# Loop split of the sync engine's layer-0 schedule: which steps are unrolled, and the weight loads, scratch DMAs and row clearing issued from them

A Trainium2 kernel in raw Bass, reviewed for correctness before it was run.

## The reference

~~~python
import numpy as np
import jax
import jax.numpy as jnp
def _softmax(x, axis=-1):
    return jax.nn.softmax(x, axis=axis)
def _gelu(x):
    return jax.nn.gelu(x, approximate=True)
def _silu(x):
    return jax.nn.silu(x)
def _sigmoid(x):
    return jax.nn.sigmoid(x)
def _layernorm(x, axis=-1, eps=1e-05):
    m = jnp.mean(x, axis=axis, keepdims=True)
    v = jnp.var(x, axis=axis, keepdims=True)
    return (x - m) / jnp.sqrt(v + eps)
def _scatter_add(tgt, idx, src, axis=0):
    return tgt.at[idx].add(src)
def _segment_sum(src, seg, n):
    return jax.ops.segment_sum(src, seg, n)
kernel_name = 'mk_xattn_ffn_d2_seqx_r8_a79cae'
def setup_inputs(seed: int=0):
    np.random.seed(seed)
    _w = jnp.asarray
    def _rec_inputs():
        import jax
        import jax.numpy as jnp
        _rk = jax.random.key(seed)
        x = -0.0002928 + 1 * jax.random.normal(jax.random.fold_in(_rk, 1), (32, 128, 128), jnp.float32)
        _lenS = 128 - jax.random.randint(jax.random.fold_in(_rk, 7), (32,), 0, max(1, 128 // 4) + 1, jnp.int32)
        _lenS2 = 128 - jax.random.randint(jax.random.fold_in(_rk, 8), (32,), 0, max(1, 128 // 4) + 1, jnp.int32)
        _ctx_1024P = jax.random.normal(jax.random.fold_in(_rk, 11), (32, 16, 128), jnp.float32)
        _ctx_1024c = jax.random.dirichlet(jax.random.fold_in(_rk, 511), 0.3 * jnp.ones((16,), jnp.float32), (32, 128))
        _ctx_1024t = jnp.einsum('bsk,bkd->bsd', _ctx_1024c, _ctx_1024P)
        _ctx_1024t = _ctx_1024t * jax.lax.rsqrt(jnp.mean(jnp.square(_ctx_1024t)) + 1e-12) * 0.953939
        ctx_1024 = -1.39393e-06 + 0.999914 * (_ctx_1024t + 0.3 * jax.random.normal(jax.random.fold_in(_rk, 611), (32, 128, 128), jnp.float32))
        _validS = jnp.arange(128)[None, :] < _lenS[:, None]
        _validS2 = jnp.arange(128)[None, :] < _lenS2[:, None]
        _causal = jnp.tril(jnp.ones((128, 128), dtype=bool))
        mask_BxS2_bf1 = jnp.ones((32, 128), dtype=bool)
        mask_BxS_ik0 = jnp.where(jnp.broadcast_to(_validS[:, :], (32, 128)), 0, 1).astype(jnp.int32)
        return (x, ctx_1024, mask_BxS2_bf1, mask_BxS_ik0)
    x, ctx_1024, mask_BxS2_bf1, mask_BxS_ik0 = _rec_inputs()
    def _L0_xattn_setup():
        import jax, jax.numpy as jnp
        import numpy as np
        N_HEADS = 16
        D_MODEL = 128
        HEAD_DIM = D_MODEL // N_HEADS
        MASK_FILL = -100000000.0
        def _split_heads(x):
            B, S, _ = x.shape
            return x.reshape(B, S, N_HEADS, HEAD_DIM).transpose(0, 2, 1, 3)
        key = jax.random.key(seed)
        ks = jax.random.split(key, 12)
        B, L, P = (2, 256, 256)
        s = 1.0 / np.sqrt(D_MODEL).astype(np.float32)
        inp = {'q': jax.random.normal(ks[0], (B, L, D_MODEL), dtype=jnp.float32), 'k': jax.random.normal(ks[1], (B, P, D_MODEL), dtype=jnp.float32), 'v': jax.random.normal(ks[2], (B, P, D_MODEL), dtype=jnp.float32), 'attention_mask': jnp.ones((B, P), dtype=bool), 'Wq': jax.random.normal(ks[3], (D_MODEL, D_MODEL), dtype=jnp.float32) * s, 'bq': jnp.zeros((D_MODEL,), dtype=jnp.float32), 'Wk': jax.random.normal(ks[4], (D_MODEL, D_MODEL), dtype=jnp.float32) * s, 'bk': jnp.zeros((D_MODEL,), dtype=jnp.float32), 'Wv': jax.random.normal(ks[5], (D_MODEL, D_MODEL), dtype=jnp.float32) * s, 'bv': jnp.zeros((D_MODEL,), dtype=jnp.float32), 'Wo': jax.random.normal(ks[6], (D_MODEL, D_MODEL), dtype=jnp.float32) * s, 'bo': jnp.zeros((D_MODEL,), dtype=jnp.float32)}
        return inp
    _L0_xattn_all = _L0_xattn_setup()
    _L0_xattn_in = {k: v for k, v in _L0_xattn_all.items() if k in ('Wq', 'bq', 'Wk', 'bk', 'Wv', 'bv', 'Wo', 'bo')}
    del _L0_xattn_all
    def _L0_ffn_setup():
        import jax, jax.numpy as jnp
        import numpy as np
        TOP_K = 2
        key = jax.random.key(seed)
        k1, k2, k3, k4 = jax.random.split(key, 4)
        B, S, D, E = (4, 256, 128, 8)
        x = jax.random.normal(k1, (B, S, D), dtype=jnp.float32)
        w_gate = jax.random.normal(k2, (D, E), dtype=jnp.float32) * 0.02
        w1 = jax.random.normal(k3, (E, D, 4 * D), dtype=jnp.float32) * 0.02
        w2 = jax.random.normal(k4, (E, 4 * D, D), dtype=jnp.float32) * 0.02
        return {'x': x, 'w_gate': w_gate, 'w1': w1, 'w2': w2}
    _L0_ffn_all = _L0_ffn_setup()
    _L0_ffn_in = {k: v for k, v in _L0_ffn_all.items() if k in ('w_gate', 'w1', 'w2')}
    del _L0_ffn_all
    def _L1_xattn_setup():
        import jax, jax.numpy as jnp
        import numpy as np
        HEADS = 16
        DIM_HEAD = 64
        SCALE = DIM_HEAD ** (-0.5)
        MASK_NEG = 1000000.0
        def _split_heads(t):
            b, n, _ = t.shape
            return t.reshape(b, n, HEADS, DIM_HEAD).transpose(0, 2, 1, 3)
        key = jax.random.key(seed)
        ks = jax.random.split(key, 6)
        B, N, M, D = (2, 256, 256, 128)
        inner = HEADS * DIM_HEAD
        x = jax.random.normal(ks[0], (B, N, D), dtype=jnp.float32)
        context = jax.random.normal(ks[1], (B, M, D), dtype=jnp.float32)
        mask = jax.random.randint(ks[2], (B, N), 0, 2, dtype=jnp.int32)
        Wq = jax.random.normal(ks[3], (D, inner), dtype=jnp.float32) * D ** (-0.5)
        Wkv = jax.random.normal(ks[4], (D, 2 * inner), dtype=jnp.float32) * D ** (-0.5)
        Wout = jax.random.normal(ks[5], (inner, D), dtype=jnp.float32) * inner ** (-0.5)
        bout = jnp.zeros((D,), dtype=jnp.float32)
        return {'x': x, 'context': context, 'mask': mask, 'Wq': Wq, 'Wkv': Wkv, 'Wout': Wout, 'bout': bout}
    _L1_xattn_all = _L1_xattn_setup()
    _L1_xattn_in = {k: v for k, v in _L1_xattn_all.items() if k in ('Wq', 'Wkv', 'Wout', 'bout')}
    del _L1_xattn_all
    def _L1_ffn_setup():
        import jax, jax.numpy as jnp
        import numpy as np
        B, S, D = (4, 256, 128)
        N_EXPERTS, EXPERT_SIZE = (16, 32)
        WIDTH = N_EXPERTS * EXPERT_SIZE
        key = jax.random.key(seed)
        k_x, k_w1, k_w2, k_g = jax.random.split(key, 4)
        x = jax.random.normal(k_x, (B, S, D), dtype=jnp.float32)
        w1 = jax.random.normal(k_w1, (D, WIDTH), dtype=jnp.float32) / np.sqrt(D).astype(np.float32)
        b1 = jnp.zeros((WIDTH,), dtype=jnp.float32)
        w2 = jax.random.normal(k_w2, (WIDTH, D), dtype=jnp.float32) / np.sqrt(WIDTH).astype(np.float32)
        b2 = jnp.zeros((D,), dtype=jnp.float32)
        return {'x': x, 'w1': w1, 'b1': b1, 'w2': w2, 'b2': b2}
    _L1_ffn_all = _L1_ffn_setup()
    _L1_ffn_in = {k: v for k, v in _L1_ffn_all.items() if k in ('w1', 'b1', 'w2', 'b2')}
    del _L1_ffn_all
    return {'x': x, 'ctx_1024': ctx_1024, 'mask_BxS2_bf1': mask_BxS2_bf1, 'mask_BxS_ik0': mask_BxS_ik0, 'L0_xattn_Wq': _L0_xattn_in['Wq'], 'L0_xattn_bq': _L0_xattn_in['bq'], 'L0_xattn_Wk': _L0_xattn_in['Wk'], 'L0_xattn_bk': _L0_xattn_in['bk'], 'L0_xattn_Wv': _L0_xattn_in['Wv'], 'L0_xattn_bv': _L0_xattn_in['bv'], 'L0_xattn_Wo': _L0_xattn_in['Wo'], 'L0_xattn_bo': _L0_xattn_in['bo'], 'L0_ffn_w_gate': _L0_ffn_in['w_gate'], 'L0_ffn_w1': _L0_ffn_in['w1'], 'L0_ffn_w2': _L0_ffn_in['w2'], 'L1_xattn_Wq': _L1_xattn_in['Wq'], 'L1_xattn_Wkv': _L1_xattn_in['Wkv'], 'L1_xattn_Wout': _L1_xattn_in['Wout'], 'L1_xattn_bout': _L1_xattn_in['bout'], 'L1_ffn_w1': _L1_ffn_in['w1'], 'L1_ffn_b1': _L1_ffn_in['b1'], 'L1_ffn_w2': _L1_ffn_in['w2'], 'L1_ffn_b2': _L1_ffn_in['b2']}
def reference(x, ctx_1024, mask_BxS2_bf1, mask_BxS_ik0, L0_xattn_Wq, L0_xattn_bq, L0_xattn_Wk, L0_xattn_bk, L0_xattn_Wv, L0_xattn_bv, L0_xattn_Wo, L0_xattn_bo, L0_ffn_w_gate, L0_ffn_w1, L0_ffn_w2, L1_xattn_Wq, L1_xattn_Wkv, L1_xattn_Wout, L1_xattn_bout, L1_ffn_w1, L1_ffn_b1, L1_ffn_w2, L1_ffn_b2):
    import jax
    import jax.numpy as jnp
    def _L0_xattn_ref(q, k, v, attention_mask, Wq, bq, Wk, bk, Wv, bv, Wo, bo):
        import jax, jax.numpy as jnp
        import numpy as np
        N_HEADS = 16
        D_MODEL = 128
        HEAD_DIM = D_MODEL // N_HEADS
        MASK_FILL = -100000000.0
        def _split_heads(x):
            B, S, _ = x.shape
            return x.reshape(B, S, N_HEADS, HEAD_DIM).transpose(0, 2, 1, 3)
        qm = _split_heads(q @ Wq.T + bq)
        km = _split_heads(k @ Wk.T + bk)
        vm = _split_heads(v @ Wv.T + bv)
        scores = jnp.einsum('bnlh,bnph->bnlp', qm, km) / np.sqrt(HEAD_DIM).astype(np.float32)
        mask = attention_mask[:, None, None, :]
        scores = jnp.where(mask, scores, MASK_FILL)
        attn = jax.nn.softmax(scores, axis=-1)
        out = jnp.einsum('bnlp,bnph->bnlh', attn, vm)
        B, _, L, _ = out.shape
        out = out.transpose(0, 2, 1, 3).reshape(B, L, D_MODEL)
        return out @ Wo.T + bo
    def _L0_ffn_ref(x, w_gate, w1, w2):
        import jax, jax.numpy as jnp
        import numpy as np
        TOP_K = 2
        B, S, D = x.shape
        E = w1.shape[0]
        xt = x.reshape(-1, D)
        T = xt.shape[0]
        logits = xt @ w_gate
        topk_vals, topk_idx = jax.lax.top_k(logits, TOP_K)
        gates = jax.nn.softmax(topk_vals, axis=-1)
        comb = jnp.zeros((T, E), dtype=x.dtype)
        comb = comb.at[jnp.arange(T)[:, None], topk_idx].add(gates)
        out = jnp.zeros_like(xt)
        for e in range(E):
            h = jax.nn.relu(xt @ w1[e])
            y = h @ w2[e]
            out = out + comb[:, e:e + 1] * y
        return out.reshape(B, S, D)
    def _L1_xattn_ref(x, context, mask, Wq, Wkv, Wout, bout):
        import jax, jax.numpy as jnp
        import numpy as np
        HEADS = 16
        DIM_HEAD = 64
        SCALE = DIM_HEAD ** (-0.5)
        MASK_NEG = 1000000.0
        def _split_heads(t):
            b, n, _ = t.shape
            return t.reshape(b, n, HEADS, DIM_HEAD).transpose(0, 2, 1, 3)
        kv = context @ Wkv
        k, v = jnp.split(kv, 2, axis=-1)
        q = x @ Wq
        q, k, v = (_split_heads(q), _split_heads(k), _split_heads(v))
        dots = jnp.einsum('bhnd,bhmd->bhnm', q, k) * SCALE
        dots = dots - (1.0 - mask.astype(jnp.float32))[:, None, :, None] * MASK_NEG
        attn = jax.nn.softmax(dots, axis=-1)
        out = jnp.einsum('bhnm,bhmd->bhnd', attn, v)
        b, h, n, d = out.shape
        out = out.transpose(0, 2, 1, 3).reshape(b, n, h * d)
        return out @ Wout + bout
    def _L1_ffn_ref(x, w1, b1, w2, b2):
        import jax, jax.numpy as jnp
        import numpy as np
        B, S, D = (4, 256, 128)
        N_EXPERTS, EXPERT_SIZE = (16, 32)
        WIDTH = N_EXPERTS * EXPERT_SIZE
        h = jax.nn.relu(jnp.einsum('bsd,dw->bsw', x, w1) + b1)
        return jnp.einsum('bsw,wd->bsd', h, w2) + b2
    x = x + _L0_xattn_ref(_layernorm(x, axis=-1), ctx_1024, ctx_1024, mask_BxS2_bf1, L0_xattn_Wq, L0_xattn_bq, L0_xattn_Wk, L0_xattn_bk, L0_xattn_Wv, L0_xattn_bv, L0_xattn_Wo, L0_xattn_bo)
    x = x + _L0_ffn_ref(_layernorm(x, axis=-1), L0_ffn_w_gate, L0_ffn_w1, L0_ffn_w2)
    x = x + _L1_xattn_ref(_layernorm(x, axis=-1), ctx_1024, mask_BxS_ik0, L1_xattn_Wq, L1_xattn_Wkv, L1_xattn_Wout, L1_xattn_bout)
    x = x + _L1_ffn_ref(_layernorm(x, axis=-1), L1_ffn_w1, L1_ffn_b1, L1_ffn_w2, L1_ffn_b2)
    return x
_drawn_inputs = setup_inputs
def setup_inputs(seed=0):
    import zlib
    import numpy as np
    out = dict(_drawn_inputs(seed))
    spreads = {'L0_xattn_bq': (0.0, 0.391),
     'L0_xattn_bk': (0.0, 0.8),
     'L0_xattn_bv': (0.0, 0.1),
     'L0_xattn_bo': (0.0, 0.1),
     'L1_xattn_bout': (0.0, 0.1),
     'L1_ffn_b1': (0.0, 0.1),
     'L1_ffn_b2': (0.0, 0.1)}
    factors = {}
    for name, (base, spread) in spreads.items():
        noise = np.random.default_rng([zlib.crc32(name.encode()), seed]).standard_normal(out[name].shape)
        drawn = base * np.exp(spread * noise) if base else spread * noise
        out[name] = jnp.asarray(drawn.astype(out[name].dtype))
    for name, factor in factors.items():
        out[name] = (out[name] * factor).astype(out[name].dtype)
    return out
~~~

## The kernel before

This version deadlocked:

~~~text
DeadlockException: Deadlock detected!
simulate(): machine quiescent with 18 timeline(s) still parked — deadlock:
  core 0 I-1087: parked on SemWait { wait: SyncWait { sync_type: semaphore, id: 194, ant_name: Some("rt_var"), wait_mode: sem_ge_imm, wait_value: Some(32), wait_reg: None }, receive_overhead_ns: 35 }
  core 0 I-1089: parked on DeviceAcquire { device: Engine { engine: Pool, component: WAIT_STAGE }, role: OTHER, parts: DeviceParts { mask: 65535, mode: 0 } }
  core 0 I-1890: parked on SemWait { wait: SyncWait { sync_type: semaphore, id: 113, ant_name: Some("l1_tr"), wait_mode: sem_ge_imm, wait_value: Some(1), wait_reg: None }, receive_overhead_ns: 8 }
  core 0 I-1892: parked on DeviceAcquire { device: Engine { engine: Activation, component: WAIT_STAGE }, role: OTHER, parts: DeviceParts { mask: 65535, mode: 0 } }
  core 0 I-1894: parked on DeviceAcquire { device: Engine { engine: Activation, component: WAIT_STAGE }, role: OTHER, parts: DeviceParts { mask: 65535, mode: 0 } }
  core 0 I-1896: parked on DeviceAcquire { device: Engine { engine: Activation, component: WAIT_STAGE }, role: OTHER, parts: DeviceParts { mask: 65535, mode: 0 } }
  core 0 I-1898: parked on DeviceAcquire { device: Engine { engine: Activation, component: WAIT_STAGE }, role: OTHER, parts: DeviceParts { mask: 65535, mode: 0 } }
  core 0 I-1900: parked on DeviceAcquire { device: Engine { engine: Activation, component: WAIT_STAGE }, role: OTHER, parts: DeviceParts { mask: 65535, mode: 0 } }
[cut]
~~~

Parts that the change does not touch are left out, as marked.

~~~python
import concourse.bass as bass
from concourse import mybir
from contextlib import ExitStack
FP32 = mybir.dt.float32
FP32R = mybir.dt.float32r
BF16 = mybir.dt.bfloat16
U8 = mybir.dt.uint8
U32 = mybir.dt.uint32
I32 = mybir.dt.int32
ALU = mybir.AluOpType
ACT = mybir.ActivationFunctionType
AXX = mybir.AxisListType.X
NB = 32
P = 128
NH = 16
G = 4
NU = NH // G
DH0 = P // NH
DH1 = 64
INNER = NH * DH1
PAIRS = INNER // P
NE = 8
HC = 4
REPS = 4
TILE = 2 * P
REGION = NB * P + TILE
MAX_TILES = 2 * NB * P // TILE + NE
EPS = 1e-5
FILL0 = 1e8
FILL1 = 1e6
def bf16_parts(value):
# ... lines 32 to 38 left out
    return parts
def over_steps(engine, step, first, last, ahead, behind=2):
    loop_start = (behind + 1) // 2
    loop_end = (NB - 1 - ahead) // 2
# ... lines 43 to 59 left out
def build(nc, x, ctx_in, mask_keys, mask_queries, wq0, bq0, wk0, bk0, wv0, bv0, wo0, bo0,
          gate_w, moe_w1, moe_w2, wq1, wkv1, wout1, bout1, ffn_w1, ffn_b1, ffn_w2, ffn_b2, out, c_dram, xs, ys):
    ctx = ExitStack()
    with ctx:
        def sb(name, shape, dt=FP32):
            return ctx.enter_context(nc.sbuf_tensor(name, shape, dt))
        def sem(name):
            return ctx.enter_context(nc.semaphore(name))
        ctx.enter_context(nc.allow_non_contiguous_dma(reason="small bias and weight layouts"))
        bank = [ctx.enter_context(nc.psum_tensor(f"bank{i}", [P, 512], FP32)) for i in range(8)]
        S_BANK, T_BANK = bank[0:2], bank[2:4]
# ... lines 71 to 82 left out
        X = sb("X", [P, NB, P])
# ... lines 84 to 100 left out
        YT = sb("YT", [P, 2, NH, P])
        VZ = YT
        qkT = YT[:, 1, :, :].rearrange("p (i k) s -> p i k s", i=2)
        A = sb("A", [P, NH, P])
# ... lines 105 to 111 left out
        fb1 = sb("fb1", [P, HC])
        stats = sb("stats", [P, 3, 6])
        mv = sb("mv", [P, 3, 2])
        veps = sb("veps", [P, 3, 1])
        rstd = sb("rstd", [P, 3, 1])
        XN = sb("XN", [P, 2, P])
        CX = sb("CX", [P, 2, P])
        XCT = sb("XCT", [P, 2, 2, P])
        QF = sb("QF", [P, 2, NU, P])
        HF = sb("HF", [P, 2, NU, P])
        QS = sb("QS", [P, 2, NU, P], FP32R)
        QC, KC, PARTS = QF[:, 0, 0, :], QF[:, 1, 0, :], HF[:, 0, :, :]
        KBD = sb("KBD", [P, 2, NU, G, P], FP32R)
        wide = sb("wide", [P, 2 * 2 * PAIRS, P])
        XK = wide[:, 0:2, :]
        nat1 = wide[:, 2 * PAIRS:, :].rearrange("p (i k) s -> p i (k s)", i=2)
        V1 = wide[:, 0:2 * PAIRS, :].rearrange("p (a k) s -> p a (k s)", a=2).rearrange("p a (h d) -> p a h d", h=NH)
        OT = wide[:, 2 * PAIRS:, :].rearrange("p (a k) s -> p a k s", a=2)
        OT0 = sb("OT0", [P, 2, P])
        RB = sb("RB", [P, P])
        nmx = sb("nmx", [P, 2, NH])
        den = sb("den", [P, 2, NH])
        rden = sb("rden", [P, 2, NH])
        PR = sb("PR", [P, NU, G * P])
        PT = sb("PT", [P, 2, G * P])
        XND = sb("XND", [P, P])
        XDT = sb("XDT", [P, P])
        H = sb("H", [P, 2, HC, P])
        lgs = sb("lgs", [P, NE])
        top8 = sb("top8", [P, 8])
        topi = sb("topi", [P, 8], U32)
        hot1 = sb("hot1", [P, 2, NE])
        chosen = sb("chosen", [P, NE], BF16)
        next_row = sb("next_row", [P, NE])
        place = sb("place", [P, NE])
        picked = sb("picked", [P, 2, NE])
        scat_idx = sb("scat_idx", [P, 2, 2], U32)
        route = [HF[:].rearrange("p a g s -> p (a g s)").rearrange("p (w n e) -> p w n e", w=4, n=NB)[:, w]
                 for w in range(4)]
        topv = sb("topv", [P, 2, NB])
        tope = sb("tope", [P, 2, NB])
        gap = sb("gap", [P, NB])
        egap = sb("egap", [P, NB])
        gate = sb("gate", [P, 2, NB])
        tiles = sb("tiles", [P, 4, NE + 1])
        tile_start = sb("tile_start", [P, NE + 1], I32)
        row_shift = sb("row_shift", [P, NE], I32)
        slot_f = sb("slot_f", [P, 2, NB])
        slot = sb("slot", [P, 2, NB], U32)
        XL, XT, YB = (PR[:, k, 0:TILE].rearrange("p (h s) -> p h s", h=2) for k in range(3))
        gidx = sb("gidx", [P, 2, 2], U32)
        GY = QF[:, 0, :, :].rearrange("p (a i) s -> p a i s", a=2)
        acc = QF[:, 1, 0:2, :]
        ld_bias, ld_mask, ld_w0, ld_w1, ld_ffn = (sem(s) for s in ("ld_bias", "ld_mask", "ld_w0", "ld_w1", "ld_ffn"))
        ld_bqk, ld_gate, ld_nat1, ld_x0, ld_x, ld_w2, ld_mq = (
            sem(s) for s in ("ld_bqk", "ld_gate", "ld_nat1", "ld_x0", "ld_x", "ld_w2", "ld_mq"))
        vz_zeroed, l1_tr, l1_copy, l1_a, l1_done, rows_clear = (
            sem(s) for s in ("vz_zeroed", "l1_tr", "l1_copy", "l1_a", "l1_done", "rows_clear"))
        const_ready, pool_self, dve_self = (sem(s) for s in ("const_ready", "pool_self", "dve_self"))
        set_pe, set_copy, rows_moved, bd_zeroed = (sem(s) for s in ("set_pe", "set_copy", "rows_moved", "bd_zeroed"))
        rows_zeroed = sem("rows_zeroed")
        c_ready, c_stored, c_loaded = (sem(s) for s in ("c_ready", "c_stored", "c_loaded"))
        parts_ready, out_stored = sem("parts_ready"), [sem("out_stored0"), sem("out_stored1")]
        def wait_apart(engine, *counts):
            counts = [(s, v if isinstance(v, int) else engine.to_reg(v)) for s, v in counts]
            engine.wait_ge(const_ready, 1)
            for s, v in counts:
                wait(engine, s, v)
        def names(prefix, words):
            return {w: sem(f"{prefix}_{w}") for w in words.split()}
        common = "stat var veps rstd xn ctx0 ctx1 tr xct "
        a = names("a", common + "kq v0 qc qh ql kc kh kl kw qw vc qs bd s mx e rd rb t pt0 pt1 pv oT rt oN o x")
        c = names("c", common + "v vc y yc s mx e rd nm t pt0 pt1 pv oT o x")
        rt = names("rt", "stat var veps rstd xn kept tr xct lg lgc top8 topi tope hot chosen cnt place next picked slots "
                         "placed sc0 sc1 zeroed tiles final gap egap")
        b = names("b", "xl tr xt h0 h1 hr0 hr1 y0 y1 yc0 yc1 st")
        mix = names("mix", "idx g0 g1 first done")
        d = names("d", "stat var veps rstd xn tr xct h hr y x")
        block = ctx.enter_context(nc.Block())
        x_v = x.rearrange("b s d -> s b d")
        flat_mask = mask_keys.rearrange("b s -> (b s)")
        def norm_dve_stats(dve, s, prev_x, m, p):
            if prev_x is not None:
                wait(dve, prev_x, m + 1)
            nc.vector.bn_stats(stats[:, p, :], X[:, m, :]).then_inc(s["stat"], 1)
            wait_apart(dve, (s["stat"], m + 1), (s["rstd"], m - 1))
            nc.vector.bn_aggr(mv[:, p, :], stats[:, p, :]).then_inc(s["var"], 1)
        def norm_pool(pool, s, m, p):
            p = 2 if s is d or s is rt else p
            wait_apart(pool, (s["var"], m + 1))
            nc.gpsimd.tensor_scalar(veps[:, p, :], mv[:, p, 1:2], EPS, None, ALU.add).then_inc(s["veps"], 1)
            wait(pool, s["veps"], m + 1)
            wait(pool, s["xn"], m if s is d or s is rt else m - 1)
            nc.gpsimd.tensor_tensor(rstd[:, p, :], veps[:, p, :], expo[:], ALU.pow).then_inc(s["rstd"], 1)
        def norm_dve_apply(dve, s, m, p):
            wait(dve, s["rstd"], m + 1)
            wait(dve, s["tr"], m - 1)
            nc.vector.tensor_scalar(XN[:, p, :], X[:, m, :], mv[:, p, 0:1], rstd[:, p, :],
                                    ALU.subtract, ALU.mult).then_inc(s["xn"], 1)
        def norm_alone_stats(dve, s, prev, m):
            wait_apart(dve, (prev, m + 1))
            nc.vector.bn_stats(stats[:, 2, :], X[:, bass.ds(m, 1), :].rearrange("p o d -> p (o d)")).then_inc(s["stat"], 1)
            wait_apart(dve, (s["stat"], m + 1), (s["rstd"], m))
            nc.vector.bn_aggr(mv[:, 2, :], stats[:, 2, :]).then_inc(s["var"], 1)
        def norm_alone_apply(dve, s, m):
            wait(dve, s["rstd"], m + 1)
            wait(dve, s["tr"], m)
            if s is rt:
                wait(dve, s["kept"], m)
            nc.vector.tensor_scalar(XND[:], X[:, bass.ds(m, 1), :].rearrange("p o d -> p (o d)"), mv[:, 2, 0:1],
                                    rstd[:, 2, :], ALU.subtract, ALU.mult).then_inc(s["xn"], 1)
        def load_ctx(sp, s, m, p):
            wait(sp, s["tr"], m - 1)
            sp.dma_start(CX[:, p, :], ctx_in[m]).then_inc(s[f"ctx{p}"], 16)
        def scale_pool(pool, s, m, p, g):
            wait(pool, s["rd"], NU * m + g + 1)
            unit = PR[:, g, :].rearrange("p (j k) -> p j k", j=G)
            nc.gpsimd.tensor_tensor(unit, unit, rden[:, p, G * g:G * g + G].unsqueeze(2).broadcast_to([P, G, P]),
                                    ALU.mult).then_inc(s["nm"], 1)
        def diagonal(p):
            first = VZ[:, p, :, 0:DH0]
            (row, (step, count), inner) = first.ap
            return bass.AP(first.tensor, first.offset, [row, [step + DH0, count], inner])
        def scaled_units(n, p):
            return [(n - 1, 1 - p, NU - 1)] + [(n, p, g) for g in range(NU - 1)]
        def spread(m_parity, operand):
            base = 2 * 4 * P * m_parity + 4 * P * operand
            return ys[base:base + 4 * P, :]
        def slots(n, p):
            q = 1 - p
            return [((n, p, k), (n - 1, q, k + 2) if k < 2 else (n, p, k - 2), (n - 1, q, k + 1) if k < 3 else (n, p, 0))
                    for k in range(NU)]
        @block.sync
        def _(sp):
            for src, i in ((wq0, 0), (wk0, 1)):
                sp.dma_start(nat0[:, i, :], src).then_inc(ld_w0, 16)
            sp.dma_start(X[:, 0:2, :], x_v[:, 0:2, :]).then_inc(ld_x0, 16)
            def early_loads(n):
                if n == -3:
                    for i, src in enumerate((bq0, bk0)):
                        sp.dma_start(bqk[:, i:i + 1], src.unsqueeze(1)).then_inc(ld_bqk, 16)
                    sp.dma_start(mk_bc[:, 0:4 * P], flat_mask[0:4 * P].partition_broadcast(P)).then_inc(ld_mask, 16)
                    sp.dma_start(mk3[:], flat_mask.partition_broadcast(3)).then_inc(ld_mask, 16)
                    for src, i in ((wv0, 2), (wo0, 3)):
                        sp.dma_start(nat0[:, i, :], src).then_inc(ld_w2, 16)
                    for i, src in enumerate((bv0, bo0, bout1, ffn_b2)):
                        sp.dma_start(brow_f[0:1, i, 0, :], src.unsqueeze(0)).then_inc(ld_bias, 16)
                    sp.dma_start(gw[:], gate_w).then_inc(ld_gate, 16)
                if n == -1:
                    sp.wait_ge(const_ready, 1)
                    sp.wait_ge(parts_ready, 1)
                    for r in range(3):
                        sp.dma_start(brow[r:r + 1, :, :], brow_b[0:1, :, r, :]).then_inc(rows_moved, 16)
                    sp.wait_ge(rows_zeroed, 3)
                    sp.dma_start(ys[2 * NB * P:, :].rearrange("(k p) d -> p k d", p=P),
                                 zero[:].unsqueeze(1).broadcast_to([P, 2 * NE, P])).then_inc(rt["zeroed"], 16)
                if n == 0:
                    sp.dma_start(w1[:], moe_w1.rearrange("e d h -> d e h")).then_inc(ld_ffn, 16)
                    sp.dma_start(mq_i[:], mask_queries).then_inc(ld_mq, 16)
                if n == 1:
                    sp.dma_start(w2[:], moe_w2.rearrange("e (c p) d -> p e c d", p=P)).then_inc(ld_ffn, 16)
                if n == 2:
                    sp.dma_start(nat1[:, 0, :], wq1).then_inc(ld_nat1, 16)
                    sp.dma_start(nat1[:, 1, :], wkv1[:, 0:INNER]).then_inc(ld_nat1, 16)
                    sp.dma_start(wv1[:], wkv1[:, INNER:]).then_inc(ld_w1, 16)
                if n == 3:
                    sp.dma_start(wout[:], wout1.rearrange("(c p) d -> p c d", p=P)).then_inc(ld_w1, 16)
                    sp.dma_start(f1[:], ffn_w1).then_inc(ld_ffn, 16)
                    sp.dma_start(f2[:], ffn_w2.rearrange("(c p) d -> p c d", p=P)).then_inc(ld_ffn, 16)
                    sp.dma_start(fb1[:], ffn_b1.rearrange("(c p) -> p c", p=P)).then_inc(ld_ffn, 16)
            def zero_rows(k):
                rows = xs.rearrange("(e r) d -> r e d", e=NE)[bass.ds(k * P, P)]
                sp.dma_start(rows, zero[:].unsqueeze(1).broadcast_to([P, NE, P])).then_inc(rows_clear, 16)
            def step0(n, p):
                if exists(n + 1):
                    m = n + 1
                    if isinstance(n, int) and m < 2:
                        sp.wait_ge(bd_zeroed, m + 1)
                    wait_apart(sp, (a["kw"], 16 * (m + 1)), (a["s"], NU * (m - 1)))
                    for j in range(G):
                        rows = spread(1 - p, 1).rearrange("(g j x) s -> j x g s", g=NU, j=G)[j]
                        sp.dma_start(KBD[32 * j:32 * j + 32, 1 - p, :, j, :].bitcast(FP32), rows).then_inc(a["bd"], 16)
                    wait_apart(sp, (a["qw"], 32 * (m + 1)))
                    sp.dma_start(QS[:, 1 - p, :, :].bitcast(FP32),
                                 spread(1 - p, 0).rearrange("(g x) s -> x g s", g=NU)).then_inc(a["qs"], 16)
                if exists(n + 3):
                    load_ctx(sp, a, n + 3, 1 - p)
                if isinstance(n, int):
                    early_loads(n)
                if exists(n):
                    zero_rows(n)
                if exists(n + 2):
                    m = n + 2
                    wait_apart(sp, (a["kl"], m + 1), (a["bd"], 16 * G * (m - 1)))
                    sp.dma_start(spread(p, 1).rearrange("(c o i) s -> c o i s", o=2, i=2),
                                 PARTS[:, 0:2, :].unsqueeze(1).broadcast_to([P, 2, 2, P])).then_inc(a["kw"], 16)
                    wait_apart(sp, (a["ql"], m + 1), (a["qs"], 16 * (m - 1)))
                    for o in range(2):
                        sp.dma_start(spread(p, 0).rearrange("(c o i) s -> o c i s", o=2, i=2)[o],
                                     PARTS[:, 2 + o, :].unsqueeze(1).broadcast_to([P, 2, P])).then_inc(a["qw"], 16)
            over_steps(sp, step0, -3, NB, 3)
            sp.wait_ge(c_ready, 1)
            sp.dma_start(c_dram, mq_b[:]).then_inc(c_stored, 16)
            sp.wait_ge(c_stored, 16)
            sp.wait_ge(rows_zeroed, 5)
            sp.dma_start(c_rows[0:3, :].rearrange("r (b s) -> r b s", b=NB), c_dram.rearrange("b r s -> r b s")).then_inc(c_loaded, 16)
            sp.wait_ge(rt["tiles"], 1)
            starts = [sp.value_load(tile_start[0:1, e:e + 1], min_val=0, max_val=MAX_TILES) for e in range(NE + 1)]
            sp.wait_ge(rt["sc0"], NB * 16)
            sp.wait_ge(rt["sc1"], NB * 16)
            sp.wait_ge(rt["zeroed"], 16)
            for e in range(NE):
                shift = sp.value_load(row_shift[0:1, e:e + 1], min_val=0, max_val=e * REGION)
                with sp.Fori(starts[e], starts[e + 1]) as t:
                    row = nc.s_assert_within(t * TILE + shift, e * REGION, e * REGION + NB * P)
                    wait_apart(sp, (b["tr"], t))
                    sp.dma_start(XL, xs[bass.ds(row, TILE), :].rearrange("(p h) d -> p h d", h=2)).then_inc(b["xl"], 16)
            total = starts[NE]
            wait_apart(sp, (b["tr"], total))
            sp.dma_start(XL, xs[0:TILE, :].rearrange("(p h) d -> p h d", h=2)).then_inc(b["xl"], 16)
            wait_apart(sp, (b["xl"], total * 16 + 16))
            def step1(n, p):
                if exists(n + 2):
                    load_ctx(sp, c, n + 2, p)
                if exists(n - 2):
                    wait(sp, d["x"], n - 1)
                    sp.dma_start(out[n - 2], acc[:, p, :]).then_inc(out_stored[p], 16)
            over_steps(sp, step1, -2, NB + 1, 3)
            sp.wait_ge(out_stored[0], 8 * NB)
            sp.wait_ge(out_stored[1], 8 * NB)
        @block.gpsimd
        def _(pool):
            nc.gpsimd.memset(ident[:], 0.0).then_inc(pool_self, 1)
            nc.gpsimd.memset(patt[0:1, 3:], 0.0)
            for k in range(3):
                nc.gpsimd.memset(patt[0:1, k:k + 1], bf16_parts(FILL0)[k])
            nc.gpsimd.memset(one1[:], 1.0)
            nc.gpsimd.memset(expo[:], -0.5)
            pool.wait_ge(pool_self, 1)
            nc.gpsimd.affine_select(out=ident[:], in_=ident[:], compare_op=ALU.not_equal, fill=1.0, base=0,
                                    pattern=[[-1, P]], channel_multiplier=1).then_inc(const_ready, 1)
            flat_kbd = KBD[:].rearrange("p a g j s -> p a (g j s)").bitcast(FP32)
            nc.gpsimd.memset(flat_kbd[:, 0, :], 0.0).then_inc(bd_zeroed, 1)
            nc.gpsimd.memset(ones3[:], 0.0).then_inc(pool_self, 1)
            nc.gpsimd.memset(brow[:], 0.0).then_inc(pool_self, 1)
            def late_constants(n):
                if n == -2:
                    pool.wait_ge(pool_self, 3)
                    nc.gpsimd.memset(ones3[0:3, :], 1.0).then_inc(rows_zeroed, 1)
                    nc.gpsimd.memset(mk_rows[:].bitcast(FP32), 0.0).then_inc(rows_zeroed, 1)
                    nc.gpsimd.memset(flat_kbd[:, 1, :], 0.0).then_inc(bd_zeroed, 1)
                    nc.gpsimd.memset(zero[:], 0.0).then_inc(rows_zeroed, 1)
                    nc.gpsimd.iota(iota_e[:], [[1, NE]], base=0, channel_multiplier=0, allow_small_or_imprecise_dtypes=True)
                    nc.gpsimd.iota(iota_t[:], [[TILE, NB - 1]], base=TILE, channel_multiplier=0, allow_small_or_imprecise_dtypes=True)
                    nc.gpsimd.memset(onesb[:], 1.0)
                    nc.gpsimd.memset(upper[:], 1.0).then_inc(pool_self, 1)
                    nc.gpsimd.iota(next_row[:], [[REGION, NE]], base=0, channel_multiplier=0, allow_small_or_imprecise_dtypes=True)
                    nc.gpsimd.iota(region[:], [[REGION, NE]], base=0, channel_multiplier=0, allow_small_or_imprecise_dtypes=True)
                    pool.wait_ge(pool_self, 4)
                    nc.gpsimd.affine_select(out=upper[:], in_=upper[:], compare_op=ALU.is_gt, fill=0.0, base=0,
                                            pattern=[[1, P]], channel_multiplier=-1).then_inc(rows_zeroed, 1)
                if n == 0:
                    nc.gpsimd.memset(ones_row[:].bitcast(FP32), 0.0).then_inc(pool_self, 1)
                    pool.wait_ge(pool_self, 5)
                    nc.gpsimd.memset(ones_row[0:3, :], 1.0)
                    nc.gpsimd.memset(c_rows[:].bitcast(FP32), 0.0).then_inc(rows_zeroed, 1)
            def step0(n, p):
                if exists(n - 1):
                    wait_apart(pool, (a["rd"], n), (a["rt"], n - 1))
                    nc.gpsimd.tensor_copy(RB[:].rearrange("p (h d) -> p h d", h=NH),
                                          rden[:, 1 - p, :].unsqueeze(2).broadcast_to([P, NH, DH0])).then_inc(a["rb"], 1)
                if exists(n - 2):
                    norm_pool(pool, rt, n - 2, p)
                if exists(n + 3):
                    norm_pool(pool, a, n + 3, 1 - p)
                if isinstance(n, int):
                    late_constants(n)
                for k in (1, 2):
                    if exists(n - 4):
                        wait_apart(pool, (rt["placed"], n - 3), (rt["kept"], n - 3), (rows_clear, 16 * (n - 3)))
                        nc.gpsimd.indirect_dma_start(xs, bass.IndirectOffsetOnAxis(scat_idx[:, p, k - 1:k], 0), XK[:, p, :],
                                                     None).then_inc(rt[f"sc{p}"], 16)
                if exists(n - 2):
                    wait_apart(pool, (rt["xn"], n - 1), *([(rt[f"sc{p}"], 2 * loads(n - 4, p))] if exists(n - 4) else []))
                    nc.gpsimd.tensor_copy(XK[:, p, :], XND[:]).then_inc(rt["kept"], 1)
            over_steps(pool, step0, -3, NB + 3, 3, 4)
            pool.wait_ge(rt["tiles"], 1)
            total = pool.value_load(tile_start[0:1, NE:NE + 1], min_val=NE, max_val=MAX_TILES)
            pool.wait_ge(rt["zeroed"], 16)
            with pool.Fori(0, total) as t:
                wait_apart(pool, (b["yc0"], t + 1), (b["yc1"], t + 1))
                pool.dma_start(ys[bass.ds(t * TILE, TILE), :].rearrange("(p h) d -> p h d", h=2), YB).then_inc(b["st"], 16)
            pool.wait_ge(rt["final"], 1)
            wait_apart(pool, (b["st"], total * 16))
            def step1(n, p):
                for k, (m, r, g) in enumerate(scaled_units(n, p)):
                    if exists(m):
                        scale_pool(pool, c, m, r, g)
                    if k == 0 and exists(n - 2):
                        norm_pool(pool, d, n - 2, p)
                    if k == 1 and exists(n + 2):
                        norm_pool(pool, c, n + 2, p)
                    if k == 2 and exists(n + 3):
                        g = n + 3
                        wait_apart(pool, (mix["done"], g - 1))
                        nc.gpsimd.tensor_copy(gidx[:, 1 - p, :].unsqueeze(2), slot[:, :, bass.ds(g, 1)]).then_inc(mix["idx"], 1)
                        wait_apart(pool, (mix["idx"], g + 1))
                        for i in range(2):
                            nc.gpsimd.indirect_dma_start(GY[:, 1 - p, i, :], None, ys,
                                                         bass.IndirectOffsetOnAxis(gidx[:, 1 - p, i:i + 1], 0)).then_inc(mix[f"g{1 - p}"], 16)
            over_steps(pool, step1, -3, NB + 1, 3)
        @block.scalar
        def _(act):
            for k in range(5):
                lo, hi = (2, 8) if k == 0 else (6 * k + 2, 6 * k + 8)
                act.dma_start(X[:, lo:hi, :], x_v[:, lo:hi, :]).then_inc(ld_x, 16)
            act.dma_start(mk_bc[:, 4 * P:], flat_mask[4 * P:].partition_broadcast(P)).then_inc(ld_x, 16)
            def read_xct(s, m, p, both, free_sem, free_count):
                M_BANK = M2_BANK if s is a else bank[7]
                act.wait_ge(s["tr"], m + 1)
                wait(act, free_sem, free_count)
                k = 2 if both else 1
                nc.scalar.activation(XCT[:, p, 0:k, :], M_BANK[:, 0:k * P].rearrange("p (k s) -> p k s", k=k),
                                     ACT.Copy).then_inc(s["xct"], 1)
            def exponentials(s, m, p, g):
                wait_apart(act, (s["mx"], NU * m + g + 1), (s["t"], NU * (m - 1) + g + 1))
                for j in range(G):
                    h = G * g + j
                    last = nc.scalar.activation(PR[:, g, j * P:(j + 1) * P], S_BANK[g % 2][:, j * P:(j + 1) * P], ACT.Exp,
                                                bias=nmx[:, p, h:h + 1], accum_out=den[:, p, h:h + 1])
                last.then_inc(s["e"], 1)
            def read_PT(s, m, g):
                act.wait_ge(s["t"], NU * m + g + 1)
                wait(act, s["pv"], NU * m + g - 1)
                nc.scalar.activation(PT[:, g % 2, :], T_BANK[g % 2][:], ACT.Copy).then_inc(s["pt1"], 1)
            def step0(n, p):
                q, m, l = 1 - p, n + 1, n + 2
                if exists(l):
                    read_xct(a, l, p, True, a["v0"], l - 1)
                if exists(n):
                    exponentials(a, n, p, 0)
                if exists(l):
                    act.wait_ge(a["qc"], l + 1)
                    wait(act, a["qw"], 32 * l)
                    nc.scalar.activation(PARTS[:, 2, :].bitcast(FP32R), QC, ACT.Copy).then_inc(a["qh"], 1)
                if exists(n):
                    exponentials(a, n, p, 1)
                if exists(n - 1):
                    read_PT(a, n - 1, 3)
                if exists(n - 1):
                    act.wait_ge(a["pv"], NU * n)
                    wait(act, a["o"], n - 2)
                    nc.scalar.activation(OT0[:, q, :], bank[6][:, 0:P], ACT.Copy).then_inc(a["oT"], 1)
                if exists(n):
                    exponentials(a, n, p, 2)
                if exists(n):
                    exponentials(a, n, p, 3)
                    read_PT(a, n, 1)
                if exists(m):
                    act.wait_ge(a["v0"], m + 1)
                    wait(act, a["pv"], NU * (m - 1))
                    nc.scalar.activation(diagonal(q), M_BANK[:, 0:P].rearrange("p (h d) -> p h d", h=NH),
                                         ACT.Copy).then_inc(a["vc"], 1)
            over_steps(act, step0, -3, NB, 3)
            for t in range(4):
                act.wait_ge(l1_tr, t + 1)
                i, k = t // 2, 4 * (t % 2)
                nc.scalar.activation(qkT[:, i, k:k + 4, :].rearrange("p c s -> p (c s)"), bank[t][:], ACT.Copy).then_inc(l1_copy, 1)
            for g in range(NU):
                act.wait_ge(l1_a, g + 1)
                even_odd = A[:, 8 * (g // 2):8 * (g // 2) + 8, :].rearrange("p (j o) s -> p o j s", o=2)
                nc.scalar.activation(even_odd[:, g % 2], bank[g][:].rearrange("p (j s) -> p j s", j=G), ACT.Copy,
                                     scale=float(DH1) ** -0.5).then_inc(l1_done, 1)
            act.wait_ge(rt["gap"], 1)
            nc.scalar.activation(egap[:], gap[:], ACT.Exp).then_inc(rt["egap"], 1)
            act.wait_ge(rt["tiles"], 1)
            total = act.value_load(tile_start[0:1, NE:NE + 1], min_val=NE, max_val=MAX_TILES)
            with act.Fori(0, total) as t:
                for k in range(2):
                    act.wait_ge(b[f"h{k}"], t + 1)
                    act.wait_ge(b[f"y{k}"], t)
                    nc.scalar.activation(H[:, k, :, :].rearrange("p c s -> p (c s)"), bank[k][:], ACT.Relu).then_inc(b[f"hr{k}"], 1)
            def step1(n, p):
                q, m = 1 - p, n + 1
                def read_v(half):
                    act.wait_ge(c["v"], 2 * m + half + 1)
                    wait(act, c["pv"], NU * (m - 1))
                    nc.scalar.activation(V1[:, q, 8 * half:8 * half + 8, :], bank[4][:].rearrange("p (h d) -> p h d", h=8),
                                         ACT.Copy).then_inc(c["vc"], 1)
                def read_heads(half):
                    act.wait_ge(c["pv"], NU * (n - 1) + 2 * half + 2)
                    wait(act, c["o"], n - 2)
                    nc.scalar.activation(OT[:, q, 4 * half:4 * half + 4, :].rearrange("p c s -> p (c s)"), bank[5 + half][:],
                                         ACT.Copy).then_inc(c["oT"], 1)
                if exists(m):
                    read_xct(c, m, q, True, c["s"], NU * (m - 1))
                if exists(n):
                    exponentials(c, n, p, 0)
                if exists(n - 1):
                    read_heads(0)
                if exists(n):
# ... lines 513 to 525 left out
                if exists(m):
                    read_v(1)
            over_steps(act, step1, -2, NB + 1, 3)
        @block.vector
        def _(dve):
# ... lines 531 to 574 left out
            def read_PT(s, m, g):
                dve.wait_ge(s["t"], NU * m + g + 1)
                wait(dve, s["pv"], NU * m + g - 1)
                nc.vector.tensor_copy(PT[:, g % 2, :], T_BANK[g % 2][:]).then_inc(s["pt0"], 1)
            def step0(n, p):
                q, l = 1 - p, n + 2
                if isinstance(n, int):
# ... lines 582 to 664 left out
                if exists(n - 1):
                    dve.wait_ge(a["o"], n)
                    xrow = X[:, bass.ds(n - 1, 1), :].rearrange("p o d -> p (o d)")
                    nc.vector.tensor_tensor(xrow, M2_BANK[:, 0:P], xrow, ALU.add).then_inc(a["x"], 1)
            over_steps(dve, step0, -3, NB + 3, 3, 4)
            dve.wait_ge(rt["slots"], NB)
            dve.wait_ge(rt["next"], NB)
# ... lines 672 to 712 left out
            def step1(n, p):
# ... lines 714 to 783 left out
                if exists(n - 1):
                    dve.wait_ge(c["o"], n)
                    xrow = X[:, bass.ds(n - 1, 1), :].rearrange("p o d -> p (o d)")
                    nc.vector.tensor_tensor(xrow, bank[7][:, 0:P], xrow, ALU.add).then_inc(c["x"], 1)
            over_steps(dve, step1, -2, NB + 1, 3)
        @block.tensor
        def _(pe):
# ... lines 791 to 828 left out
            def transpose_in(s, m, p, both, m_free, m_count):
                M_BANK = M2_BANK if s is a else bank[7]
# ... lines 831 to 838 left out
            def transpose_unit(s, m, g):
# ... lines 840 to 843 left out
                last.then_inc(s["t"], 1)
            def step0(n, p):
                q, m, l = 1 - p, n + 1, n + 2
                if isinstance(n, int):
# ... lines 848 to 875 left out
                for k, (scored, turned, used) in enumerate(slots(n, p)):
# ... lines 877 to 910 left out
                    if k == 3 and exists(n - 1):
# ... lines 912 to 917 left out
                        mm(M2_BANK[:, 0:P], ones3[:], brow[:, 1, :], start=False, stop=True).then_inc(a["o"], 1)
            over_steps(pe, step0, -3, NB + 3, 3, 4)
            pe.wait_ge(l1_done, NU)
            pe.wait_ge(ld_ffn, 80)
# ... lines 922 to 947 left out
            def step1(n, p):
# ... lines 949 to 987 left out
                for k, (scored, turned, used) in enumerate(slots(n, p)):
# ... lines 989 to 1041 left out
                    if k == 3 and exists(m):
                        project_v(1)
            over_steps(pe, step1, -2, NB + 1, 3)
_INS = ["x", "ctx_1024", "mask_BxS2_bf1", "mask_BxS_ik0", "L0_xattn_Wq", "L0_xattn_bq", "L0_xattn_Wk", "L0_xattn_bk",
        "L0_xattn_Wv", "L0_xattn_bv", "L0_xattn_Wo", "L0_xattn_bo", "L0_ffn_w_gate", "L0_ffn_w1", "L0_ffn_w2",
        "L1_xattn_Wq", "L1_xattn_Wkv", "L1_xattn_Wout", "L1_xattn_bout", "L1_ffn_w1", "L1_ffn_b1", "L1_ffn_w2", "L1_ffn_b2"]
def kernel(**inputs):
# ... lines 1049 to 1053 left out
    for name in _INS:
        a = _np.ascontiguousarray(inputs[name])
        arrays[f"in_{name}_dram"] = a
        args.append(nc.dram_tensor(f"in_{name}_dram", a.shape, mybir.dt.from_np(a.dtype), kind="ExternalInput").ap())
    args.append(nc.dram_tensor("out_0_dram", (NB, P, P), FP32, kind="ExternalOutput").ap())
    args.append(nc.dram_tensor("query_mask_parts", (NB, 3, P), BF16, kind="Internal").ap())
    for name, rows in (("expert_inputs", NE * REGION), ("expert_outputs", MAX_TILES * TILE)):
        args.append(nc.dram_tensor(name, (rows, P), FP32, kind="Internal").ap())
# ... lines 1062 to 1065 left out
~~~

## The change

The sync engine drives layer 0 as a software pipeline. Most steps run in a hardware loop, and the first and last few are unrolled in Python so that they can carry one-off work. The change passes a `behind` of 4 to `over_steps` for this schedule, as the Pool, Vector and Tensor schedules of layer 0 already do. Steps 2 and 3 then become unrolled, so the layer-1 attention and FFN weights that `early_loads` ties to those steps are fetched there, well ahead of their use.

~~~diff
--- before.py
+++ after.py
@@ -308,9 +308,9 @@
                     wait_apart(sp, (a["ql"], m + 1), (a["qs"], 16 * (m - 1)))
                     for o in range(2):
                         sp.dma_start(spread(p, 0).rearrange("(c o i) s -> o c i s", o=2, i=2)[o],
                                      PARTS[:, 2 + o, :].unsqueeze(1).broadcast_to([P, 2, P])).then_inc(a["qw"], 16)
-            over_steps(sp, step0, -3, NB, 3)
+            over_steps(sp, step0, -3, NB, 3, 4)
             sp.wait_ge(c_ready, 1)
             sp.dma_start(c_dram, mq_b[:]).then_inc(c_stored, 16)
             sp.wait_ge(c_stored, 16)
             sp.wait_ge(rows_zeroed, 5)
~~~

## The check

The check is the build for the chip, then a run in the instruction-level simulator with its race detector on. The run must end, and the outputs must be finite and agree with the reference within bounds. The ways it can end:

A. it passes
B. a data race: two accesses to the same memory (SBUF, PSUM or DRAM) that nothing orders, a PSUM bank conflict among them
C. a semaphore race: a wait that different increments can meet, or an increment or clear that is not ordered with a wait and can change what the wait sees
D. deadlock or hang: instructions wait on each other for ever, whether the build finds the cycle, the simulator stops, or the run times out
E. NaN or inf turns up in an output or on the way
F. wrong values: finite, but they differ from the reference by more than the check allows
G. a read of memory that was never written or still holds another tile's data, or an access out of bounds
H. the build refuses the kernel: no space, an operand or instruction that the hardware rules do not allow, or a check of the builder such as low-precision accumulation
I. the chip stops the program with an error

## The review, before the run

**What the change moves.** `loop_start = (behind + 1) // 2` gives 1 for the default and 2 for `behind=4`. `loop_end` stays (32-1-3)//2 = 14. With two steps per trip, the old loop began at n=2 and the new one begins at n=4. `early_loads(n)` runs only under `if isinstance(n, int)`. In the old version its branches `n == 2` and `n == 3` therefore never ran, and `nat1`, `wv1`, `wout`, `f1`, `f2` and `fb1` were never loaded.

**Does that explain the deadlock?** ACT is parked on `l1_tr >= 1`, which PE should raise after transposing `nat1`. Pool is parked on `rt_var >= 32`, the last norm of layer 0, which depends on DVE and PE. A PE stalled on `ld_nat1` in a late unrolled step would explain both. The PE wait itself is in omitted lines, so this is an inference.

**Counts after the change.**
- `ld_nat1`: two loads, 32.
- `ld_w1`: `wv1` and `wout`, 32.
- `ld_ffn`: `w1` (n=0), `w2` (n=1), `f1`, `f2`, `fb1` (n=3), 5 × 16 = 80. This meets `pe.wait_ge(ld_ffn, 80)` exactly. It is the full total, so no partial set of completions can satisfy it.

**Other conditions in SP `step0`.**
- The `bd_zeroed` guard needs m<2, so n is at most 0; it is unaffected.
- `exists(n)`, `exists(n+1)`, `exists(n+2)` and `exists(n+3)` hold at n=2 and 3, so those steps issue the same DMAs as before, with constant counts.
- `zero_rows(n)` still runs once for each of 0..31.

**Buffers of the newly executed loads.** `nat1` is `wide[:, 16:32]`. `XK`, live in layer 0, is `wide[:, 0:2]`, so they are disjoint. `OT` shares the upper half but is written only in `step1`, after the transposes. `qkT` overlays `VZ[:, 1]`. ACT writes it after its own n=32 step waited `a["pv"]` for `NU*32`, so the last PE read is over. The remaining targets except `fb1` are allocated in omitted lines.

**DRAM scratch in `ys`.** The write for m waits `a["bd"] >= 64*(m-1)` while bd(m-1) is in flight. The Trainium skill's DMA page warns that increments of two DMAs in flight can add up to one threshold. For the query half, `ql(m)` should follow `qh(m)`. ACT issues `qh(m)` after `exponentials(a, n, p, 0)` for m-2, and those need scores that read `qs(m-2)`. The key half depends on DVE order that is not shown. Neither is altered here.

**`rows_clear`.** Pool waits `16 * (n - 3)` for block n-4 while later `zero_rows` DMAs may be outstanding on the same semaphore. Strictly, those could meet the wait. Almost all of layer 0 ran in the previous version and the report was a deadlock, but a detector that reports late could still object.

**Other schedules left at `behind=2`.** ACT `step0` reaches back to n-1 and has no integer-only work. SP and Pool `step1` reach back to n-2, which is 0 at n=2. The visible parts are safe.

**Expert phase.** Each `XL` load waits for `b["tr"]` to reach t, so one load is in flight. Tiles read at most 4096 rows per region, all of them cleared. `out_stored` is 16 stores × 16 = 256 = `8 * NB` per parity.

**Numerics.** No arithmetic changes; the loads carry the intended weights.

**Least trust.** The layer-1 preparation, the expert loop and `step1` lie beyond where the previous version stopped, and much of their PE and DVE code is omitted. Next comes the shared `rows_clear` count.

Chances: A 0.75, B 0.06, C 0.05, D 0.06, E 0.01, F 0.04, G 0.02, H 0.01, I 0.00.

Forecast: A

## The result

The version failed with a semaphore race.

~~~text
SemaphoreRace: Pool (I-1165) waits for semaphore $117 rows_clear >= 496, which can be met by SP (I-350) (incremented it to 496) and also by SP (I-351) (incremented it to 512): on hardware the wait may pass after either.
~~~

## The repair

A later version passed the same check. Against the failing version:

~~~diff
--- before.py
+++ after.py
@@ -274,18 +274,19 @@
                     sp.dma_start(nat1[:, 0, :], wq1).then_inc(ld_nat1, 16)
                     sp.dma_start(nat1[:, 1, :], wkv1[:, 0:INNER]).then_inc(ld_nat1, 16)
                     sp.dma_start(wv1[:], wkv1[:, INNER:]).then_inc(ld_w1, 16)
                 if n == 3:
                     sp.dma_start(wout[:], wout1.rearrange("(c p) d -> p c d", p=P)).then_inc(ld_w1, 16)
                     sp.dma_start(f1[:], ffn_w1).then_inc(ld_ffn, 16)
                     sp.dma_start(f2[:], ffn_w2.rearrange("(c p) d -> p c d", p=P)).then_inc(ld_ffn, 16)
                     sp.dma_start(fb1[:], ffn_b1.rearrange("(c p) -> p c", p=P)).then_inc(ld_ffn, 16)
             def zero_rows(k):
+                wait_apart(sp, (rows_clear, 16 * k))
                 rows = xs.rearrange("(e r) d -> r e d", e=NE)[bass.ds(k * P, P)]
                 sp.dma_start(rows, zero[:].unsqueeze(1).broadcast_to([P, NE, P])).then_inc(rows_clear, 16)
             def step0(n, p):
                 if exists(n + 1):
                     m = n + 1
                     if isinstance(n, int) and m < 2:
                         sp.wait_ge(bd_zeroed, m + 1)
                     wait_apart(sp, (a["kw"], 16 * (m + 1)), (a["s"], NU * (m - 1)))
                     for j in range(G):
~~~

## Why

**The fault.** Every `zero_rows(k)` is one DMA that adds 16 to a single counter:

`sp.dma_start(rows, zero[:].unsqueeze(1).broadcast_to([P, NE, P])).then_inc(rows_clear, 16)`

SP issues it for k = 0 to 31, and the failing version never waits on `rows_clear` between two of them. Pool uses the counter as a prefix mark. Before it scatters block n-4 it waits for `(rows_clear, 16 * (n - 3))`, meaning "the row groups of blocks 0 to n-4 are cleared".

**The arithmetic of the message.** 496 is 16 × 31, so n - 3 = 31, n = 34 and the block is 30. The wait is meant for `zero_rows(30)`, which takes the count from 480 to 496. `zero_rows(31)` takes it to 512.

The two DMAs are issued back to back, taking `exists` to mean an index from 0 to 31 (its body is left out). In SP step 30, nothing follows `zero_rows(30)`, because `exists(n + 2)` asks for 32. In step 31, `exists(n + 1)` and `exists(n + 3)` are false and `early_loads` has no branch for 31, so `zero_rows(31)` is the first thing issued. The adjacent numbers I-350 and I-351 agree.

With both in flight, the count can reach 496 from a mixture of their completions. The wait then no longer says that `zero_rows(30)` has landed.

**Why 496 and not an earlier value.** This part is inference. Up to step 29, each `zero_rows(n)` is followed on SP by the `a["kw"]` DMA of block n+2, and step n+1 waits for `16 * (m + 1)` of it before issuing the next clearing DMA. Both DMAs have 128 as their slowest dimension on each side, so by the Trainium skill's DMA page both use 16 engines, and each engine's semaphore write lands after its earlier writes. That wait therefore orders `zero_rows(n)` before `zero_rows(n+1)`. The chain ends after step 29. The last wait, 512, is the full total and is unambiguous. Whether the checker reasons this way is not shown.

**What the change has to do with it.** It did not create the fault. The clearing DMAs, Pool's wait and `loop_end` are the same in both versions. In the earlier version Pool was parked on `rt_var` >= 32. That is `norm_pool(pool, rt, n - 2, p)` with m = 31, so n = 33, ahead of the scatter waits of steps 33 and 34. The wait for 496 was never reached. With the missing loads in place the run got further and met it.

**The repair.** One line does it:

`wait_apart(sp, (rows_clear, 16 * k))`

SP now issues `zero_rows(k)` only after all earlier clearing DMAs have completed. `zero_rows(31)` waits for 496 first, so only `zero_rows(30)` can bring the count there. This is a cure and not a silencing: at most one clearing DMA is outstanding, so each threshold names one DMA. It adds no cycle, since SP waits only on DMAs it has already issued. The `const_ready` wait inside `wait_apart` plays no part in the fix. A later version with this line passed; the printed diff holds nothing else.

If the inference above is right, a wait before `zero_rows(31)` alone would do; not run.

**Not settled.** The checker's exact rule, and which of step 34's two scatter waits is I-1165.

## On a chip

The early pass is possible on a chip: the Trainium skill's DMA page says that two DMAs in flight on one semaphore can fill each other's count, so the wait for 496 may pass while part of `zero_rows(30)` is outstanding. By the code, data is lost only if block 30 is scattered into rows 3840 to 3967 of some expert's region and the late zeros then overwrite it, which, if each expert's rows are filled in order from the start of its region (the placing code is left out), needs that expert to receive more than 3840 of the 3968 rows that blocks 0 to 30 can give it. No run shown tells whether that happens with these inputs.

## The review in hindsight

The review named the cause and chose another letter. It wrote that Pool waits `16 * (n - 3)` "while later `zero_rows` DMAs may be outstanding on the same semaphore. Strictly, those could meet the wait", ranked it second in least trust, and gave C 0.05.

The step that went wrong is the dismissal: "Almost all of layer 0 ran in the previous version and the report was a deadlock". It allowed that "a detector that reports late could still object", but counted the relevant wait as most likely exercised already. The review had itself identified Pool's park on `rt_var` >= 32 as the last norm of layer 0. That is m = 31, n = 33, and in `step0` the norm stands before the scatter. The waits for 480 and 496 therefore lay beyond the stop, and the earlier run said nothing about them.

It also treated all the `zero_rows` DMAs alike. Writing out SP steps 30 and 31 from the `exists(...)` conditions shows that the `a["kw"]` DMA, present in each of steps 0 to 29, drops out in step 30 and its wait in step 31, leaving two increments of `rows_clear` adjacent with no wait between them.

The account of the old deadlock and the counts of `ld_nat1`, `ld_w1` and `ld_ffn` fit the result: this run got past the point where Pool had stopped.

## What to carry to other kernels

When a consumer waits for a partial count on a semaphore that several DMAs increment, check that every DMA beyond that count is issued only after the counted ones are known to have landed, or that each DMA in flight has its own semaphore. Write out the drain steps of a pipeline separately: a guard that drops other work there can also drop the wait that kept two increments apart. A run that deadlocked says nothing about the waits it did not reach, so place each parked engine in its own schedule before counting anything after it as tested.
